# A change to a kernel

A Trainium2 kernel in raw Bass. Each change is traced through the code before it is run; then its result is given, and at the end why.

## The inputs

From the reference program:

~~~python
kernel_name = 'mk_conv_attn_hybrid_d2_conv_nchw384_r2_3d1904'
~~~

The reference program's inputs, by name, type and shape:

~~~text
x: float32 [16, 192, 32, 32]
L0_conv_ln_g: float32 [192, 32, 32]
L0_conv_ln_b: float32 [192, 32, 32]
L0_conv_wq_p: float32 [8, 24, 24]
L0_conv_bq_p: float32 [8, 24]
L0_conv_wq_d: float32 [192, 1, 3, 3]
L0_conv_bq_d: float32 [192]
L0_conv_wk_p: float32 [8, 24, 24]
L0_conv_bk_p: float32 [8, 24]
L0_conv_wk_d: float32 [192, 1, 3, 3]
L0_conv_bk_d: float32 [192]
L0_conv_wv_p: float32 [8, 24, 24]
L0_conv_bv_p: float32 [8, 24]
L0_conv_wv_d: float32 [192, 1, 3, 3]
L0_conv_bv_d: float32 [192]
L0_conv_alpha: float32 [8]
L0_conv_w_f: float32 [192, 192]
L0_conv_b_f: float32 [192]
L1_attn_W_qkv: float32 [576, 192]
L1_attn_W_proj: float32 [192, 192]
L1_attn_b_proj: float32 [192]
L1_ffn_gate_w: float32 [192, 4]
L1_ffn_gate_b: float32 [4]
L1_ffn_w1: float32 [4, 192, 768]
L1_ffn_b1: float32 [4, 768]
L1_ffn_w2: float32 [4, 768, 192]
L1_ffn_b2: float32 [4, 192]
~~~

## The kernel

This version passes the check below. Parts that the changes do not touch are left out, as marked.

~~~python
from contextlib import ExitStack
import concourse.bass as bass
from concourse import mybir
F32 = mybir.dt.float32
F32R = mybir.dt.float32r
BF16 = mybir.dt.bfloat16
I32 = mybir.dt.int32
U32 = mybir.dt.uint32
ALU = mybir.AluOpType
ACT = mybir.ActivationFunctionType
AX = mybir.AxisListType.X
NEG = -3.0e38
P = 128
BANK = 512
def hybrid_block_kernel(nc, x, ln_g, ln_b, conv_w, conv_bias_row, conv_taps, conv_bias, alpha_rows, w_f_t, b_f,
                        w_qkv_a, w_qkv_b, w_proj, w_proj_t, b_proj, gate_w_a, gate_w_b, gate_b, w1_a, w1_b, b1_t,
                        w2, b2, out):
    B, C, SH, SW = x.shape
    N = SH * SW
    NC = N // P
    HALF = C // 2
    NH, HC = conv_w.shape[1], conv_w.shape[0]
    HPH = NH // 2
    CM = conv_w.shape[2]
    PW = SW + 2
    XP = 1160
    SL = SH * PW
    TAPS = [3 * dy + dx for dy in range(3) for dx in range(3)]
    SHIFT = [PW * dy + dx for dy in range(3) for dx in range(3)]
    STACKS = [TAPS[:5], TAPS[5:]]
    KROWS = [(HC + 1) * len(s) for s in STACKS]
# ... lines 32 to 37 left out
    CB = C - P
    CE = C + E
# ... lines 40 to 45 stand in the diff
    NT = NBLK * J
    W1L = HID
    WL = 4 * W1L + J * 2 * C
    BL = J + C
    scratch = nc.dram_tensor("padded_scratch", [C, XP], F32, kind="Internal").ap()
    inside_taps = nc.dram_tensor("inside_taps", [len(TAPS), SL], F32, kind="Internal").ap()
# ... lines 52 to 56 left out
    with ExitStack() as ctx:
        base = (nc.sbuf_base + 31) // 32 * 32
        place = [0]
        def at(name, shape, dt, offset):
            return nc.alloc_sbuf_tensor_at(name, shape, dt, offset=base + offset)
# ... lines 62 to 66 left out
        def sb(name, shape, dt=F32):
            t = at(name, shape, dt, place[0])
            place[0] += size(shape, dt)
            return t
        def sb_split(name, shape):
            hi = sb(name + "_hi", shape, F32R)
            src = at(name + "_src", shape, F32, place[0])
# ... lines 74 to 77 left out
        RING = 4 * 2 * SL
        ring = [[at(f"ring{p}_{s}", [P, 2, SL], F32, (2 * p + s) * RING) for s in range(2)] for p in range(PAIRS)]
        x_sb = at("x_sb", [HALF, 2, N], F32, 2 * (PAIRS - 1) * RING)
        lng = at("lng", [HALF, 2, N], F32, 2 * PAIRS * RING)
        lnb = at("lnb", [HALF, 2, N], F32, 2 * PAIRS * RING + 4 * 2 * N)
        assert 2 * PAIRS * RING + 2 * 4 * 2 * N <= place[0]
        ident = sb("ident", [P, P])
# ... lines 85 to 98 stand in the diff
        bf_bc = sb("bf_bc", [P, CE])
        gcol = sb("gate_cols", [HALF, E])
# ... lines 101 to 112 stand in the diff
        before = sb("before", [P, E, E])
        before_k = sb("before_k", [P, NC, NC])
        opens = sb("opens", [P, NBLK // 2])
        minus_half = sb("minus_half", [P, 8])
# ... lines 117 to 125 stand in the diff
        tmv2 = sb("tmv2", [P, NC, 2])
        rstd2 = sb("rstd2", [P, 2, NC])
        mx = sb("mx", [P, NC, H])
        mx_far = sb("mx_far", [P, NC, H])
        mneg = [sb(f"mneg{g}", [P, NC, len(hs), 2], F32R) for g, hs in enumerate(GROUPS)]
# ... lines 131 to 150 left out
        R_T = place[0]
        T0 = sb("T0_hi", [P, N], F32R)
        T1 = sb("T1", [P, N], F32R)
        T2 = sb("T2_lo", [P, N], F32R)
        mrow = [at(f"mrow{g}", [2 * len(GROUPS[g]), N], F32R, R_T + 4096 * g) for g in range(3)]
# ... lines 156 to 167 stand in the diff
            return t
        gs, gx, gate, chosen, rank = (rt(name, [NC, E]) for name in "gs gx gate chosen rank".split())
        gcmp, geq = rt("gcmp", [NC, E, E]), rt("geq", [NC, E, E])
# ... lines 171 to 185 stand in the diff
        wp_src = [at(f"wp_src{i}", [P, C], F32, R + 65 * K + 768 * i) for i in range(4)]
        bp_src = at("bp_src", [P, 2], F32, R + 69 * K)
# ... lines 188 to 193 stand in the diff
        zeros = at("zeros", [P, TPC * C], F32, R + 48 * K)
# ... lines 195 to 214 left out
        def bank(b, n=1):
            return ps[:, b * BANK:(b + n) * BANK]
        def sem(name):
            return ctx.enter_context(nc.semaphore(name))
        def sems(text):
            return map(sem, text.split())
        conv_ps, qkT_ps, logit_ps, attnT_ps, mix_ps, y_ps = sems("conv_ps qkT_ps logit_ps attnT_ps mix_ps y_ps")
        lnT_ps, qk_ps, v_ps, s_ps, mT_ps, st_ps, p_used, o_ps, stat_ps, count_ps = sems(
# ... lines 223 to 241 stand in the diff
        cur_sb, bcur_sb, xT_ps, xT_hi, xT_lo, up_ps, gelu_sb, lo_sb, down_ps, acc_ps, y_acc, yrow_sb = sems(
            "cur_sb bcur_sb xT_ps xT_hi xT_lo up_ps gelu_sb lo_sb down_ps acc_ps y_acc yrow_sb")
        outT_ps, outs_sb, comb = sems("outT_ps outs_sb comb")
        xgt_ld = [sem(f"xgt_ld{n}") for n in range(3)]
        yrow_st = [sem(f"yrow_st{n}") for n in range(2)]
        got_ld = [sem(f"got_ld{n}") for n in range(2)]
        tt_ld = [sem(f"tt_ld{n}") for n in range(2)]
        out_st = [sem(f"out_st{n}") for n in range(2)]
# ... lines 250 to 252 left out
        def unpad_image(pool, i):
# ... lines 254 to 256 left out
            for h in range(2):
                nc.gpsimd.tensor_copy(xn[:, h, :].rearrange("p (a b) -> p a b", b=SW), interior(h)).then_inc(xn_flat, 1)
        def last_opened(i):
# ... lines 260 to 266 stand in the diff
            sp.dma_start(scratch.rearrange("(h p) l -> p h l", h=2), xpad[:, :, :]).then_inc(scr_w, 16)
            sp.wait_ge(scr_w, 16 * (i + 1))
            for p in range(PAIRS):
                for s, taps in enumerate(STACKS):
                    for j, tap in enumerate(taps):
                        src = scratch[2 * p * HC:2 * (p + 1) * HC, SHIFT[tap]:SHIFT[tap] + SL]
                        sp.dma_start(ring[p][s][HC * j:HC * (j + 1), :, :],
                                     src.rearrange("(h c) l -> c h l", c=HC)).then_inc(ring_ld[p], 16)
# ... lines 275 to 332 left out
        QK_ORDER = [(0, 0), (1, 0), (0, 1), (2, 0), (1, 1), (2, 1)]
# ... lines 334 to 342 left out
        COUNT_BANK = 7
        COUNT_COL = 0
# ... lines 345 to 357 left out
        LATE_USES = []
# ... lines 359 to 365 left out
        def _(sp):
# ... lines 367 to 370 left out
            sp.dma_start(wp_src[1][0:CB, :], w_proj[P:C, :]).then_inc(w_ld["proj"], 16)
            sp.dma_start(wp_src[2][0:P, :], w_proj_t[0:P, :]).then_inc(w_ld["proj"], 16)
            sp.dma_start(wp_src[3][0:CB, :], w_proj_t[P:C, :]).then_inc(w_ld["proj"], 16)
            sp.dma_start(bp_src[:, 0:1], b_proj[0:P].rearrange("(p a) -> p a", a=1)).then_inc(w_ld["proj"], 16)
# ... lines 375 to 383 stand in the diff
            sp.dma_start(ident_g[P - HALF:HALF, HALF:HALF + E], gate_w_b[0:CB, :]).then_inc(w_ld["gate"], 16)
            sp.dma_start(gw_bc[:, 0:P, :], gate_w_a.partition_broadcast(P)).then_inc(w_ld["gate"], 16)
            sp.dma_start(gw_bc[:, P:C, :], gate_w_b[0:CB, :].partition_broadcast(P)).then_inc(w_ld["gate"], 16)
            sp.wait_ge(setup_pool, 2)
            sp.dma_start(mask_scratch.rearrange("(a l) -> a l", a=1), inside[:, :]).then_inc(w_ld["inside"], 16)
            sp.wait_ge(w_ld["inside"], 16)
            for tap in TAPS:
                sp.dma_start(inside_taps[tap:tap + 1, :],
                             mask_scratch[SHIFT[tap]:SHIFT[tap] + SL].rearrange("(a l) -> a l", a=1)
# ... lines 393 to 405 stand in the diff
            sp.dma_start(wqa_src[:, :], w_qkv_a).then_inc(w_ld["qkv"], 16)
            sp.dma_start(wqb_src[:, :], w_qkv_b).then_inc(w_ld["qkv"], 16)
            sp.wait_ge(dram_written, 16 * len(TAPS))
            for p in range(PAIRS):
                for s, taps in enumerate(STACKS):
                    nt = len(taps)
# ... lines 412 to 501 left out
                sp.wait_ge(yrow_st[n], 16 * ((NBLK + 1 - n) // 2))
# ... lines 503 to 508 stand in the diff
            g.memset(wtap[1][:, :, :], 0.0).then_inc(setup_pool, 1)
            g.memset(zeros[:, :], 0.0)
            g.memset(inside[:, :], 0.0).then_inc(inside_zero, 1)
            pool.wait_ge(inside_zero, 1)
            g.memset(inside[:, 0:PW * (SH + 2)].rearrange("p (a b) -> p a b", b=PW)[:, 1:SH + 1, 1:SW + 1], 1.0
                     ).then_inc(setup_pool, 1)
# ... lines 515 to 517 left out
            g.memset(ones128[:, :], 1.0)
# ... lines 519 to 525 stand in the diff
            g.memset(nblk[:, :, :], 0.0)
            g.memset(last_blk[:, :], 0.0)
            g.memset(total_b[:, :], 0.0)
            g.iota(opens[:, :], [[BANK, NBLK // 2]], base=0, channel_multiplier=0, allow_small_or_imprecise_dtypes=True)
            g.memset(keep_q[:, :], 0.0).then_inc(setup_pool, 1)
            pool.wait_ge(setup_pool, 3)
            for m in (ident, ident_bf):
                g.affine_select(out=m[:, :], in_=m[:, :], compare_op=ALU.not_equal, fill=1.0, base=0,
                                pattern=[[-1, P]], channel_multiplier=1)
            g.affine_select(out=keep_q[:, :], in_=keep_q[:, :], compare_op=ALU.is_ge, fill=NEG, base=0,
                            pattern=[[-1, P]], channel_multiplier=1)
            g.affine_select(out=earlier[:, :], in_=earlier[:, :], compare_op=ALU.is_ge, fill=0.0, base=-1,
                            pattern=[[1, P]], channel_multiplier=-1)
            g.affine_select(out=before[:, :, :], in_=before[:, :, :], compare_op=ALU.is_ge, fill=1.0, base=0,
# ... lines 540 to 551 stand in the diff
            g.memset(KS[96:98, :, :].bitcast(F32), 1.0)
            g.iota(order_r[TP, :], [[1, NBLK]], base=0, channel_multiplier=0, allow_small_or_imprecise_dtypes=True)
            g.memset(d_expert[TP, 1:E], 1.0)
            g.memset(d_expert[TP, 0:1], float(1 - E))
            g.memset(tab_f[TP, :], float(E - 1)).then_inc(setup_pool, 1)
            pool.wait_ge(setup_pool, 6)
            def token_rstd(i, j):
                pool.wait_ge(veps, 2 * i + j + 1)
                ch = slice(TPC * j, TPC * (j + 1))
                g.tensor_tensor(rstd[:, 1, ch], rstd[:, 0, ch], minus_half[:, 0:TPC], ALU.pow).then_inc(rstd_sb, 1)
            def token_rstd2(i, j):
                pool.wait_ge(veps2, 2 * i + j + 1)
                ch = slice(TPC * j, TPC * (j + 1))
                g.tensor_tensor(rstd2[:, 1, ch], rstd2[:, 0, ch], minus_half[:, 0:TPC], ALU.pow).then_inc(rstd2_sb, 1)
            def no_later_keys(i, d):
# ... lines 567 to 569 left out
                g.affine_select(out=first, in_=first, compare_op=ALU.is_ge, fill=0.0, base=0,
                                pattern=[[0, 2], [1, P]], channel_multiplier=-1).then_inc(causal_sb, 1)
# ... lines 572 to 635 left out
        def _(dve):
            v = nc.vector
            links = [0]
            def link(ins):
                links[0] += 1
                ins.then_inc(chain, 1)
                dve.wait_ge(chain, links[0])
# ... lines 643 to 660 left out
            def gain(i, h):
                if i == 0 and h == 0:
                    dve.wait_ge(w_ld["ln"], 32)
                v.scalar_tensor_tensor(out=x_sb[:, h, :], in0=x_sb[:, h, :], scalar=img[:, 0:1],
                                       in1=lng[:, h, :], op0=ALU.subtract, op1=ALU.mult).then_inc(xg_sb, 1)
            def shift(i, h):
# ... lines 667 to 672 left out
                rows = lambda a: a.rearrange("p (a b) -> p a b", b=SW)
                v.scalar_tensor_tensor(out=interior(h), in0=rows(x_sb[:, h, :]), scalar=img[:, 5:6],
                                       in1=rows(lnb[:, h, :]), op0=ALU.mult, op1=ALU.add).then_inc(xn_sb, 1)
            for q in range(4):
                stats(0, q)
# ... lines 678 to 683 stand in the diff
            for k, rows in enumerate((P, CB)):
                v.tensor_copy(bp_row[0:rows, k, :], bp_src[0:rows, k:k + 1].to_broadcast([rows, P])
                              ).then_inc(setup_dve, 1)
            variance(0, 4)
            for h in range(2):
# ... lines 689 to 695 stand in the diff
            v.tensor_copy(w2pb[:, 0:C], bank(1)[0:CB, 0:C])
# ... lines 697 to 703 stand in the diff
                link(v.tensor_copy(hi[:, :], src[:, :]))
                link(v.tensor_tensor(lo[:, :], src[:, :], hi[:, :].bitcast(F32), ALU.subtract))
            dve.wait_ge(w_ld["gate"], 96)
            dve.wait_ge(setup_pool, 6)
            def gate_columns(of, rows):
                link(v.tensor_tensor(gtmp[0:rows, :, :], of[:, 0:C].unsqueeze(1).to_broadcast([rows, E, C]),
# ... lines 710 to 735 stand in the diff
            def channel_attention(i, f):
# ... lines 737 to 744 stand in the diff
                if k % TPC:
                    v.bn_aggr(mv[:, k - 1, :], tstat[:, k - 1, :])
                link(ins)
                if k % TPC == TPC - 1:
                    link(v.bn_aggr(mv[:, k, :], tstat[:, k, :]))
                    ch = slice(k - TPC + 1, k + 1)
                    v.tensor_scalar(veps_of[:, 0, ch], mv[:, ch, 1], 1e-5, None, ALU.add).then_inc(signal, 1)
# ... lines 752 to 766 left out
            def low_qk(i, n):
                f, nh = QK_ORDER[n]
# ... lines 769 to 937 left out
            def route(i, step):
                if step == 0:
                    gating(i)
                    second_normed(i, 0)
                if step == 1:
                    second_normed(i, 1)
                if step == 2:
                    routing(i)
                    gate_weights(i)
                if step == 3:
                    row_ranks(i)
                    open_blocks(i)
                if step == 4:
                    block_rows(i)
                    slots(i)
# ... lines 953 to 968 stand in the diff
                        token_stats(i, k - 1, y_sb, k, tmv, rstd, veps)
                    if k == TPC + 2:
                        normed(i, 0)
                token_stats(i, NC - 1, y_sb, NC, tmv, rstd, veps)
# ... lines 973 to 993 left out
                def split(n):
                    hi, lo, src = splits[n]
# ... lines 996 to 1024 left out
                    second_stats(i, k)
                for k in range(TPC, NC):
# ... lines 1027 to 1033 stand in the diff
                dve.wait_ge(gelu_sb, n + 1)
                v.tensor_tensor(g_lo[:, n % 2, :], g32[:, n % 2, :], g_hi[:, n % 2, :].bitcast(F32),
# ... lines 1036 to 1044 left out
            def answer(r, pair):
# ... lines 1046 to 1053 left out
                for tt in (2 * pair, 2 * pair + 1):
                    dve.wait_ge(y_acc, TPC * r + tt + 1)
                    ins = v.tensor_tensor(y_sb2[r % 2][:, tt, :], bank(acc_bank(r, tt))[:, C:2 * C],
# ... lines 1057 to 1087 left out
            for pair in range(2):
                answer(NBLK - 1, pair)
            for u in range(len(UNITS)):
                if finish_block(u) >= NBLK:
                    for kk, a in TERMS:
                        combine(u, kk, a)
# ... lines 1094 to 1118 stand in the diff
            def high_channels(i, j):
                for b, dst in ((4 + 2 * j, T0), (5 + 2 * j, T1)):
                    act.wait_ge(lnT_ps, 4 * i + b - 3)
                    a.activation(dst[:, BANK * j:BANK * (j + 1)], bank(b), ACT.Copy).then_inc(T_hi, 1)
            def values_out(i, k):
                act.wait_ge(v_ps, NC * i + k + 1)
                a.activation(v_sb[:, k, :], bank(4 + k % 4)[:, 0:C], ACT.Copy).then_inc(v_done, 1)
            def maxima_row(i, g, half):
                act.wait_ge(mT_ps, ND2 * i + QC * g + half + 1)
                cols = slice(BANK * half, BANK * (half + 1))
                a.activation(mrow[g][:, cols], bank(schedule(i).bank["maxima", g, half])[0:2 * len(GROUPS[g]), :],
                             ACT.Copy).then_inc(mrow_sb, 1)
                act.wait_ge(mrow_sb, ND2 * i + QC * g + half + 1)
# ... lines 1132 to 1134 left out
            def half_out(i, g, c):
                act.wait_ge(p_used, NS * i + half_done(g, c))
                half = slice(64 * c, 64 * (c + 1))
# ... lines 1138 to 1151 stand in the diff
                    if n == QK_FIRST:
                        high_channels(i, 1)
                    f, nh = QK_ORDER[n]
                    act.wait_ge(qk_ps, NQ * i + n + 1)
                    a.activation(QKh[:, f, BANK * nh:BANK * (nh + 1)], bank(n % 4), ACT.Copy).then_inc(qk_hi, 1)
# ... lines 1157 to 1216 left out
        def _(pe):
            t = nc.tensor
            pe.wait_ge(setup_pool, 5)
# ... lines 1220 to 1222 left out
            pe.wait_ge(setup_dve, 3)
            wa, wb, wta, wtb = wp_src[0], wp_src[1][0:CB, :], wp_src[2], wp_src[3][0:CB, :]
            for b, rows, la, lb in ((0, P, wa[:, 0:P], wb[:, 0:P]), (1, CB, wa[:, P:C], wb[:, P:C]),
                                    (3, P, bp_row[:, 0, :], bp_row[0:CB, 1, :])):
                t.matmul(bank(b)[0:rows, 0:C], la, wta[:, :], start=True, stop=False)
                last = t.matmul(bank(b)[0:rows, 0:C], lb, wtb, start=False, stop=True)
            last.then_inc(setup_pe, 1)
# ... lines 1230 to 1277 stand in the diff
                         start=True, stop=False, skip_group_check=True)
                t.matmul(o[:, C:CE], xn[:, 0, P * k:P * (k + 1)], gcol[:, :], start=False, stop=False,
                         skip_group_check=True)
                t.matmul(o[:, HALF:CE], xn[:, 1, P * k:P * (k + 1)], ident_g[:, :], start=False, stop=False,
                         skip_group_check=True)
                t.matmul(o[:, 0:CE], vp[:, 0, P * k:P * (k + 1)], mix[:, 0, :], start=False, stop=False,
                         skip_group_check=True)
            def last_heads(i, k):
                t.matmul(bank(k % 4)[:, 0:CE], vp[:, 1, P * k:P * (k + 1)], mix[:, 1, :], start=False, stop=True,
                         skip_group_check=True).then_inc(y_ps, 1)
            def norm_transposes(i, j):
                pe.wait_ge(xhat_sb, NC * i + TPC * (j + 1))
# ... lines 1290 to 1295 left out
            def queries_keys(i, n):
                f, nh = QK_ORDER[n]
# ... lines 1298 to 1379 left out
            def values(i, s):
# ... lines 1381 to 1389 left out
                for row0, w_of in ((0, lambda h: v_sb[:, kb, D * h:D * (h + 1)]), (64, lambda h: ones128[:, 0:D])):
                    for j, h in enumerate(GROUPS[g]):
                        last = t.matmul(bank(6 + c)[row0 + D * j:row0 + D * (j + 1), off:BANK], w_of(h),
                                        PT[:, 2 * (s % 4) + j, 0:w], start=first, stop=end,
                                        skip_group_check=True)
                last.then_inc(p_used, 1)
            def output_projection(i, k):
# ... lines 1397 to 1399 left out
                if k % TPC >= 2:
                    pe.wait_ge(o_sb, NC * i + k - 1)
                o = bank(out_bank(k))[:, 0:CE]
                t.matmul(o, aTa[:, P * k:P * (k + 1)], w2pa[:, :], start=True, stop=False)
                t.matmul(o, aTb[:, P * k:P * (k + 1)], w2pb[:, :], start=False, stop=True).then_inc(o_ps, 1)
            def counts(i):
                pe.wait_ge(rowsum_sb, i + 1)
                pe.wait_ge(o_sb, NC * (i + 1))
                o = bank(COUNT_BANK)[:, COUNT_COL:COUNT_COL + 2 * E]
                t.matmul(o[:, 0:E], earlier[:, :], rowsum[:, :], start=True, stop=True, skip_group_check=True)
# ... lines 1410 to 1437 stand in the diff
                        pe.wait_ge(y_sb, NC * i + k - 3)
# ... lines 1439 to 1560 left out
    nh, hc = a["L0_conv_bq_p"].shape
# ... lines 1562 to 1565 left out
    conv_w = per_kind([a[f"L0_conv_w{k}_p"].transpose(2, 0, 1) for k in kinds])
    conv_bias_row = per_kind([a[f"L0_conv_b{k}_p"] for k in kinds])
    conv_taps = per_kind([a[f"L0_conv_w{k}_d"].reshape(nh, hc, 9).transpose(2, 0, 1) for k in kinds])
    conv_bias = np.ascontiguousarray(per_kind([a[f"L0_conv_b{k}_d"].reshape(nh, hc) for k in kinds]).T)
    alpha_rows = np.ascontiguousarray(np.repeat(a["L0_conv_alpha"], hc).reshape(2, -1).T)
# ... lines 1571 to 1597 left out
~~~

## The check

Each version is built for the chip and then run in the instruction-level simulator with its race detector on. The run must end, and the outputs must be finite and agree with the reference within bounds. A version can fail by a data race, a semaphore race, a deadlock, NaN or inf, wrong values, a read of memory that it has not written, or a refusal by the build. The simulator fills memory that was never written with NaN and refuses most reads of bytes that still belong to an earlier tile.

## Change 1, to the kernel above

~~~diff
--- before.py
+++ after.py
@@ -40,6 +40,9 @@
     QC = N // BANK
     TPC = BANK // P
     PAIRS = NH // 2
+    W = 32
+    ROUNDS = [("pair", p) for p in range(PAIRS)] + [("values", f) for f in range(2)]
+    NR = len(ROUNDS)
     assert (N, C, CB, QC, HC * NH) == (1024, 192, 64, 2, C) and KROWS[0] <= P
     NBLK = 2 * B * N // BANK + E - 1
     OPENED = 2 * N // BANK
@@ -85,14 +88,14 @@
         slot = sb("slot", [P, 2, B * NC], U32)
         share = sb("share", [P, 2, B * NC])
         U = place[0]
-        wconv = [sb(f"wconv{s}", [P, NH, CM]) for s in range(2)]
+        wconv = [sb(f"wconv{s}", [P, NH, 3 * W]) for s in range(2)]
         wb_all = at("wb_all", [P, E, BL], F32, U)
         TAB = U + size([P, E, BL], F32)
         tab = at("tab", [1, NBLK + 1], I32, TAB)
         assert TAB + size([1, NBLK + 1], I32) <= place[0]
         wqa_hi, wqa_lo, wqa_src = sb_split("wqkv_a", [P, 3 * C])
         wqb_hi, wqb_lo, wqb_src = sb_split("wqkv_b", [P, 3 * C])
-        wf_t = sb("wf_t", [HALF, 2, CE])
+        wf_t = sb("wf_t", [2 * W, PAIRS, CE])
         w2pa = sb("wproj2_a", [P, CE])
         w2pb = sb("wproj2_b", [CB, CE])
         b2p_bc = sb("bproj2_bc", [P, CE])
@@ -101,12 +104,12 @@
         ident_g = sb("ident_gate", [HALF, HALF + E])
         gtotal = sb("gate_total", [P, E])
         gb_bc = sb("gate_b_bc", [P, E])
-        convb = sb("convb", [CM, NH])
-        ralpha = sb("ralpha", [HALF, 2])
+        convb = sb("convb", [P, NR])
+        ralpha = sb("ralpha", [P, 2])
         ident_r = sb("ident_r", [P, P], F32R)
         ident_bf = sb("ident_bf", [P, P], BF16)
         keep_q = sb("mask_rows_q", [P, P], BF16)
-        block_mask = sb("block_mask", [HALF, HALF])
+        block_mask = sb("block_mask", [P, 2 * W])
         ones_avg = sb("ones_avg", [HALF, HALF])
         earlier = sb("earlier", [P, P])
         ones128 = sb("ones128", [P, P])
@@ -117,9 +120,9 @@
         pstat = sb("pstat", [HALF, 4, 6])
         pmv = sb("pmv", [HALF, 2])
         img = sb("img", [HALF, 8])
-        lm = sb("lm", [HALF, 2, HALF])
-        mix = sb("mix", [HALF, 2, CE])
-        sm = sb("sm", [HALF, 8])
+        lm = sb("lm", [P, 2, 2 * W])
+        mix = sb("mix", [P, 2, CE])
+        sm = sb("sm", [P, 8])
         tstat = sb("tstat", [P, NC, 6])
         tmv = sb("tmv", [P, NC, 2])
         rstd = sb("rstd", [P, 2, NC])
@@ -156,12 +159,12 @@
         R = place[0]
         K = 1024
         QS = at("QS", [P, H, N], F32R, R)
-        qkt = at("qkt", [P, NC, 2, C], F32, R)
+        qkt = at("qkt", [P, NC, PAIRS, P], F32, R)
         xhat = at("xhat", [P, NC, 2 * P], F32, R)
         aTa = at("aTa", [P, N], F32, R)
         aTb = at("aTb", [CB, N], F32, R + 4 * K)
         xhat2 = at("xhat2", [P, NC, C], F32, R + 16 * K)
-        routed_at = [R + 12 * K]
+        routed_at = [R + 48 * K]
         def rt(name, shape):
             t = at(name, [P] + shape, F32, routed_at[0])
             routed_at[0] += size([P] + shape, F32)
@@ -171,15 +174,15 @@
         gsum, rowsum = rt("gsum", [NC, 4]), rt("rowsum", [E])
         cand, pick = rt("cand", [2, NC, E]), rt("pick", [2, NC])
         opened, seg = rt("opened", [E, NBLK // 2]), rt("seg", [8, E])
-        assert routed_at[0] <= R + 16 * K
-        attn_t = at("attn_t", [HALF, 2, HALF], F32, R + 22 * K)
+        assert routed_at[0] <= R + 52 * K
+        attn_t = at("attn_t", [2 * W, 2, P], F32, R + 22 * K)
         KS = at("KS", [P, H, N], F32R, R + 24 * K)
-        qkve = [at(f"qkve{s}", [CM, N], F32, R + 34 * K + 4 * K * s) for s in range(2)]
+        qk_pair = [at(f"qk_pair{s}", [P, N], F32, R_T + 4 * K * s) for s in range(2)]
         QKh = at("QKh", [P, 3, N], F32R, R + 48 * K)
         QKl = at("QKl", [P, 3, N], F32R, R + 60 * K)
         unscaled = [at(f"unscaled{g}", [P, BANK], F32, R + (48 + 2 * g) * K) for g in range(2)]
         sums = [at(f"sums{g}", [P, BANK], F32, R + (52 + 2 * g) * K) for g in range(2)]
-        vp = at("vp", [HALF, 2, N], F32, R + 54 * K)
+        vp = at("vp", [P, 2, N], F32, R + 54 * K)
         PT = at("PT", [P, 8, BANK], F32, R + 56 * K)
         A_END = R + 72 * K
         assert base + A_END <= nc.sbuf_usable_end, (base + A_END, nc.sbuf_usable_end)
@@ -188,6 +191,7 @@
         bp_row = at("bp_row", [P, 2, P], F32, R + 70 * K)
         bpb = at("bpb", [P, C], F32, R + 71 * K)
         wtap = [at(f"wtap{s}", [P, NH, CM], F32, R + 54 * K + 3 * K * s) for s in range(2)]
+        mask_wide = at("mask_wide", [P, P], F32, R + 65 * K - 512)
         inside = at("inside", [1, XP], F32, R + 60 * K)
         gw_bc = at("gate_w_bc", [P, C, E], F32, R + 51 * K)
         gtmp = at("gate_products", [P, E, C], F32, R)
@@ -223,19 +227,19 @@
             "lnT_ps qk_ps v_ps s_ps mT_ps st_ps p_used o_ps stat_ps count_ps")
         conv_sb, e_sb, mix_sb, T_hi, qk_hi, v_done, mrow_sb, p_sb, unscaled_sb, gexp_sb = sems(
             "conv_sb e_sb mix_sb T_hi qk_hi v_done mrow_sb p_sb unscaled_sb gexp_sb")
-        chain, qkT_sb, lm_sb, attn_sb, attnT_sb, y_sb, veps, xhat_sb, T_lo, qk_lo, mx_sb, mneg_sb, at_sb, o_sb = sems(
-            "chain qkT_sb lm_sb attn_sb attnT_sb y_sb veps xhat_sb T_lo qk_lo mx_sb mneg_sb at_sb o_sb")
+        chain, qkT_sb, qkT_sb2, lm_sb, attn_sb, attnT_sb, y_sb, veps, xhat_sb, T_lo, qk_lo, mx_sb, mneg_sb, at_sb, o_sb = sems(
+            "chain qkT_sb qkT_sb2 lm_sb attn_sb attnT_sb y_sb veps xhat_sb T_lo qk_lo mx_sb mneg_sb at_sb o_sb")
         veps2, xhat2_sb, gsub, rowsum_sb, count_sb, slot_sb, table_sb = sems(
             "veps2 xhat2_sb gsub rowsum_sb count_sb slot_sb table_sb")
         xstat, img_veps, xg_sb, xn_sb, xn_flat, causal_sb, rstd_sb, rstd2_sb, tb_sb, img_rstd = sems(
             "xstat img_veps xg_sb xn_sb xn_flat causal_sb rstd_sb rstd2_sb tb_sb img_rstd")
         ring_ld = [sem(f"ring_ld{p}") for p in range(PAIRS)]
-        v_dma = [sem(f"v_dma{p}") for p in range(2)]
         stack_ld = [sem(f"stack_ld{n}") for n in range(4)]
         m_ld = [[sem(f"m_ld{g}_{half}") for half in range(QC)] for g in range(len(GROUPS))]
         x_ld, scr_w, t_st, sent, cleared, dram_written = sems("x_ld scr_w t_st sent cleared dram_written")
         w_ld = {k: sem("w_ld_" + k) for k in "conv small proj qkv ln inside mask gate zero w1a w1b w2 bias".split()}
-        setup_pool, inside_zero, setup_dve, setup_pe, w_split = sems("setup_pool inside_zero setup_dve setup_pe w_split")
+        setup_pool, inside_zero, mask_rows, setup_dve, setup_pe, w_split = sems(
+            "setup_pool inside_zero mask_rows setup_dve setup_pe w_split")
         RING_LOADS = 16 * len(TAPS)
         STACK_LOADS = 16 * 6
         SENT = 16 * 2 * NC
@@ -260,7 +264,7 @@
             return min(OPENED * (i + 1) + E - 1, NBLK) - 1
         def load_image(sp, i):
             if i:
-                sp.wait_ge(conv_ps, NH * i)
+                sp.wait_ge(conv_ps, NR * i)
             sp.dma_start(x_sb[:, :, :], x[i].rearrange("(h p) a b -> p h (a b)", h=2)).then_inc(x_ld, 16)
         def load_windows(sp, i):
             sp.wait_ge(xn_sb, 2 * (i + 1))
@@ -375,9 +379,6 @@
             sp.dma_start(bp_src[0:CB, 1:2], b_proj[P:C].rearrange("(p a) -> p a", a=1)).then_inc(w_ld["proj"], 16)
             sp.dma_start(bpb[:, :], b_proj.partition_broadcast(P)).then_inc(w_ld["proj"], 16)
             sp.dma_start(bf_bc[:, 0:C], b_f.partition_broadcast(P)).then_inc(w_ld["small"], 16)
-            sp.dma_start(convb[:, :], conv_bias).then_inc(w_ld["small"], 16)
-            sp.dma_start(wf_t[:, :, 0:C], w_f_t.rearrange("(h p) o -> p h o", h=2)).then_inc(w_ld["small"], 16)
-            sp.dma_start(ralpha[:, :], alpha_rows).then_inc(w_ld["small"], 16)
             sp.dma_start(gb_bc[:, :], gate_b.partition_broadcast(P)).then_inc(w_ld["gate"], 16)
             sp.dma_start(gcol[:, :], gate_w_a[0:HALF, :]).then_inc(w_ld["gate"], 16)
             sp.dma_start(ident_g[0:P - HALF, HALF:HALF + E], gate_w_a[HALF:P, :]).then_inc(w_ld["gate"], 16)
@@ -393,13 +394,25 @@
                              ).then_inc(dram_written, 16)
             sp.dma_start(zero_rows.rearrange("(p k) c -> p (k c)", k=TPC), zeros[:, :]).then_inc(w_ld["zero"], 16)
             sp.wait_ge(setup_pool, 1)
+            for j in range(2):
+                sp.dma_start(convb[W * j:W * j + HC, 0:PAIRS], conv_bias[0:HC, j:NH:2],
+                             allow_slow_non_contiguous=True).then_inc(w_ld["small"], 16)
+                sp.dma_start(convb[W * (2 + j):W * (2 + j) + HC, 0:PAIRS], conv_bias[W:W + HC, j:NH:2],
+                             allow_slow_non_contiguous=True).then_inc(w_ld["small"], 16)
+                sp.dma_start(wf_t[W * j:W * j + HC, :, 0:C],
+                             w_f_t.rearrange("(q j d) o -> j d q o", q=PAIRS, j=2)[j]).then_inc(w_ld["small"], 16)
+            for j in range(HPH):
+                sp.dma_start(convb[W * j:W * j + HC, PAIRS:NR], conv_bias[2 * W:2 * W + HC, j:NH:HPH],
+                             allow_slow_non_contiguous=True).then_inc(w_ld["small"], 16)
+                sp.dma_start(ralpha[W * j:W * j + HC, :], alpha_rows[HC * j:HC * (j + 1), :]
+                             ).then_inc(w_ld["small"], 16)
             for s, taps in enumerate(STACKS):
                 nt = len(taps)
                 for j, tap in enumerate(taps):
-                    sp.dma_start(wconv[s][HC * j:HC * (j + 1), :, :], conv_w).then_inc(w_ld["conv"], 16)
+                    sp.dma_start(wconv[s][HC * j:HC * (j + 1), :, 0:CM], conv_w).then_inc(w_ld["conv"], 16)
                     sp.dma_start(wtap[s][HC * j:HC * (j + 1), :, :],
                                  conv_taps[tap].partition_broadcast(HC)).then_inc(w_ld["conv"], 16)
-                sp.dma_start(wconv[s][HC * nt:HC * nt + nt, :, :],
+                sp.dma_start(wconv[s][HC * nt:HC * nt + nt, :, 0:CM],
                              conv_bias_row.partition_broadcast(nt)).then_inc(w_ld["conv"], 16)
                 sp.dma_start(wtap[s][HC * nt:HC * nt + nt, :, :],
                              conv_taps[taps[0]:taps[0] + nt]).then_inc(w_ld["conv"], 16)
@@ -503,6 +516,9 @@
         @block.gpsimd
         def _(pool):
             g = nc.gpsimd
+            g.memset(convb[:, :], 0.0)
+            g.memset(wf_t[:, :, :], 0.0)
+            g.memset(ralpha[:, :], 1.0)
             g.memset(wconv[0][:, :, :], 0.0)
             g.memset(wconv[1][:, :, :], 0.0)
             g.memset(wtap[0][:, :, :], 0.0)
@@ -519,7 +535,7 @@
             g.memset(earlier[:, :], 1.0)
             g.memset(before[:, :, :], 0.0)
             g.memset(before_k[:, :, :], 0.0)
-            g.memset(block_mask[:, :], 0.0)
+            g.memset(mask_wide[:, :], 0.0)
             g.memset(ident[:, :], 0.0)
             g.memset(ident_bf[:, :], 0.0)
             g.memset(held[:, :], 0.0)
@@ -540,12 +556,15 @@
                             pattern=[[-1, E], [1, E]], channel_multiplier=0)
             g.affine_select(out=before_k[:, :, :], in_=before_k[:, :, :], compare_op=ALU.is_ge, fill=1.0, base=0,
                             pattern=[[-1, NC], [1, NC]], channel_multiplier=0)
-            bm = block_mask[:, :].rearrange("p (h c) -> p h c", c=HC)
+            bm = mask_wide[:, :].rearrange("p (h c) -> p h c", c=W)
             g.affine_select(out=bm, in_=bm, compare_op=ALU.is_ge, fill=NEG, base=0,
-                            pattern=[[-HC, HPH], [0, HC]], channel_multiplier=1).then_inc(setup_pool, 1)
+                            pattern=[[-W, P // W], [0, W]], channel_multiplier=1).then_inc(setup_pool, 1)
             pool.wait_ge(setup_pool, 4)
+            g.affine_select(out=bm, in_=bm, compare_op=ALU.is_ge, fill=NEG, base=W - 1,
+                            pattern=[[W, P // W], [0, W]], channel_multiplier=-1).then_inc(mask_rows, 1)
+            pool.wait_ge(mask_rows, 1)
             g.affine_select(out=bm, in_=bm, compare_op=ALU.is_ge, fill=NEG, base=HC - 1,
-                            pattern=[[HC, HPH], [0, HC]], channel_multiplier=-1).then_inc(setup_pool, 1)
+                            pattern=[[0, P // W], [-1, W]], channel_multiplier=0).then_inc(setup_pool, 1)
             image_rstd(pool, 0)
             pool.wait_ge(setup_pool, 5)
             pool.wait_ge(img_rstd, 1)
@@ -678,6 +697,7 @@
             partition_mean(0)
             dve.wait_ge(setup_pool, 5)
             v.tensor_copy(ident_g[:, 0:HALF], ident[0:HALF, 0:HALF])
+            v.tensor_tensor(block_mask[:, :], mask_wide[:, 0:2 * W], mask_wide[:, 2 * W:P], ALU.max)
             v.tensor_copy(ident_r[:, :], ident[:, :]).then_inc(setup_dve, 1)
             deviation(0, 4)
             dve.wait_ge(w_ld["proj"], 16 * 7)
@@ -689,7 +709,7 @@
                 gain(0, h)
             for h in range(2):
                 shift(0, h)
-            dve.wait_ge(w_ld["small"], 16 * 4)
+            dve.wait_ge(w_ld["small"], 16 * 15)
             link(v.reciprocal(ralpha[:, :], ralpha[:, :]))
             dve.wait_ge(setup_pe, 1)
             v.tensor_copy(w2pa[:, 0:C], bank(0)[:, 0:C])
@@ -697,7 +717,7 @@
             link(v.tensor_tensor(b2p_bc[:, 0:C], bank(3)[:, 0:C], bpb[:, :], ALU.add))
             dve.wait_ge(w_ld["conv"], 16 * (2 * len(TAPS) + 4))
             for s in range(2):
-                ins = v.tensor_tensor(wconv[s][:, :, :], wconv[s][:, :, :], wtap[s][:, :, :], ALU.mult)
+                ins = v.tensor_tensor(wconv[s][:, :, 0:CM], wconv[s][:, :, 0:CM], wtap[s][:, :, :], ALU.mult)
             ins.then_inc(setup_dve, 1)
             dve.wait_ge(w_ld["qkv"], 32)
             for hi, lo, src in ((wqa_hi, wqa_lo, wqa_src), (wqb_hi, wqb_lo, wqb_src)):
@@ -710,26 +730,26 @@
                                      gw_bc[0:rows, :, :].rearrange("p c e -> p e c"), ALU.mult))
                 link(v.tensor_reduce(of[:, C:CE], gtmp[0:rows, :, :], AX, ALU.add))
             def fold_gate(step):
-                if step < 2:
-                    gate_columns(wf_t[:, step, :], HALF)
+                if step == 0:
+                    for p in range(PAIRS):
+                        gate_columns(wf_t[:, p, :], 2 * W)
+                if step == 1:
+                    gate_columns(bf_bc, P)
                 if step == 2:
-                    gate_columns(bf_bc, P)
+                    gate_columns(w2pa, P)
                 if step == 3:
-                    gate_columns(w2pa, P)
+                    gate_columns(w2pb, CB)
                 if step == 4:
-                    gate_columns(w2pb, CB)
-                if step == 5:
                     gate_columns(b2p_bc, P)
                     link(v.tensor_reduce(gtotal[:, :], gw_bc[:, :, :].rearrange("p c e -> p e c"), AX, ALU.add))
-            for step in range(6):
+            for step in range(5):
                 fold_gate(step)
-            def conv_qk(i, h):
-                dve.wait_ge(qkT_ps, NH * i + h + 1)
-                src = bank(4 + h % 2).rearrange("p (k j c) -> p k j c", j=2, c=32)[:, :, :, 0:HC]
-                v.tensor_copy(qkt[:, :, :, HC * h:HC * (h + 1)], src).then_inc(qkT_sb, 1)
+            def conv_qk(i, p):
+                dve.wait_ge(qkT_ps, 2 * (PAIRS * i + p) + 1)
+                v.tensor_copy(qkt[:, 0:TPC, p, :], bank(4).rearrange("p (k c) -> p k c", c=P)).then_inc(qkT_sb, 1)
             def channel_logits(i, f):
                 dve.wait_ge(logit_ps, 2 * i + f + 1)
-                link(v.scalar_tensor_tensor(out=lm[:, f, :], in0=bank(6 + f)[0:HALF, 0:HALF],
+                link(v.scalar_tensor_tensor(out=lm[:, f, :], in0=bank(6 + f)[:, 0:2 * W],
                                             scalar=ralpha[:, f:f + 1], in1=block_mask[:, :],
                                             op0=ALU.mult, op1=ALU.add))
                 v.tensor_reduce(sm[:, f:f + 1], lm[:, f, :], AX, ALU.max, negate=True).then_inc(lm_sb, 1)
@@ -737,8 +757,9 @@
                 dve.wait_ge(e_sb, 2 * i + f + 1)
                 link(v.reciprocal(sm[:, 4 + f:5 + f], sm[:, 2 + f:3 + f]))
                 v.tensor_scalar(lm[:, f, :], lm[:, f, :], sm[:, 4 + f:5 + f], None, ALU.mult).then_inc(attn_sb, 1)
+            def transposed_attention(i, f):
                 dve.wait_ge(attnT_ps, 2 * i + f + 1)
-                v.tensor_copy(attn_t[:, f, :], bank(6 + f)[0:HALF, P:P + HALF]).then_inc(attnT_sb, 1)
+                v.tensor_copy(attn_t[:, f, :], bank(6 + f)[0:2 * W, P:2 * P]).then_inc(attnT_sb, 1)
             def token_stats(i, k, done, count, mv, veps_of, signal):
                 dve.wait_ge(done, NC * i + count)
                 ins = v.bn_stats(tstat[:, k, :], t_sb[:, k, 0:C])
@@ -953,16 +974,27 @@
                 if step == 5:
                     block_table(i)
             for i in range(B):
-                for h in range(NH):
-                    conv_qk(i, h)
-                    if h == HPH:
-                        channel_logits(i, 0)
-                    if h == HPH + 1:
-                        channel_attention(i, 0)
-                    if i:
-                        route(i - 1, h)
+                conv_qk(i, 0)
+                if i:
+                    route(i - 1, 0)
+                conv_qk(i, 1)
+                if i:
+                    route(i - 1, 1)
+                    route(i - 1, 2)
+                conv_qk(i, 2)
+                if i:
+                    route(i - 1, 3)
+                channel_logits(i, 0)
+                channel_attention(i, 0)
+                conv_qk(i, 3)
+                transposed_attention(i, 0)
+                if i:
+                    route(i - 1, 4)
                 channel_logits(i, 1)
                 channel_attention(i, 1)
+                if i:
+                    route(i - 1, 5)
+                transposed_attention(i, 1)
                 for k in range(NC):
                     channel_mixed(i, k)
                     if k:
@@ -1027,7 +1059,7 @@
                     attended(i, k)
                 for k in range(TPC, NC):
                     second_stats(i, k)
-            for step in range(NH):
+            for step in range(6):
                 route(B - 1, step)
             finish_table()
             def low_part(n):
@@ -1094,25 +1126,26 @@
         @block.scalar
         def _(act):
             a = nc.scalar
-            def conv_out(i, h):
-                act.wait_ge(conv_ps, NH * i + h + 1)
-                if h >= 2:
-                    act.wait_ge(qkT_ps, NH * i + h - 1)
-                    act.wait_ge(v_dma[h % 2], 16 * (NH * i + 2 * (h // 2)) // 2)
-                if i == 0 and h == 0:
-                    act.wait_ge(w_ld["small"], 64)
-                a.activation(qkve[h % 2][:, :], bank(2 * (h % 2), 2)[0:CM, :], ACT.Identity,
-                             bias=convb[:, h:h + 1]).then_inc(conv_sb, 1)
-                act.wait_ge(conv_sb, NH * i + h + 1)
-                act.dma_start(vp[HC * (h % HPH):HC * (h % HPH + 1), h // HPH, :],
-                              qkve[h % 2][64:64 + HC, :]).then_inc(v_dma[h % 2], 16)
+            def conv_out(i, r):
+                kind, n = ROUNDS[r]
+                act.wait_ge(conv_ps, NR * i + r + 1)
+                if kind == "pair" and n >= 2:
+                    act.wait_ge(qkT_ps, 2 * (PAIRS * i + n - 1))
+                if i == 0 and r == 0:
+                    act.wait_ge(w_ld["small"], 16 * 15)
+                dst = qk_pair[n % 2][:, :] if kind == "pair" else vp[:, n, :]
+                a.activation(dst, bank(2 * (r % 2), 2), ACT.Identity, bias=convb[:, r:r + 1]).then_inc(conv_sb, 1)
+            def conv_qk(i, p):
+                act.wait_ge(qkT_ps, 2 * (PAIRS * i + p) + 2)
+                a.activation(qkt[:, TPC:NC, p, :], bank(5).rearrange("p (k c) -> p k c", c=P), ACT.Copy
+                             ).then_inc(qkT_sb2, 1)
             def channel_exp(i, f):
                 act.wait_ge(lm_sb, 2 * i + f + 1)
                 a.activation(lm[:, f, :], lm[:, f, :], ACT.Exp, bias=sm[:, f:f + 1],
                              accum_out=sm[:, 2 + f:3 + f]).then_inc(e_sb, 1)
             def mixing(i, f):
                 act.wait_ge(mix_ps, 2 * i + f + 1)
-                a.activation(mix[:, f, :], bank(6 + f)[0:HALF, 2 * P:2 * P + CE], ACT.Copy).then_inc(mix_sb, 1)
+                a.activation(mix[:, f, :], bank(6 + f)[:, 2 * P:2 * P + CE], ACT.Copy).then_inc(mix_sb, 1)
             def gate_exp(i):
                 act.wait_ge(gsub, i + 1)
                 a.activation(gx[:, :, :], gs[:, :, :], ACT.Exp).then_inc(gexp_sb, 1)
@@ -1138,14 +1171,21 @@
                 a.activation(unscaled[g][half, :], bank(6 + c)[0:64, :], ACT.Copy)
                 a.activation(sums[g][half, :], bank(6 + c)[64:P, :], ACT.Copy).then_inc(unscaled_sb, 1)
             for i in range(B):
-                for h in range(NH):
-                    conv_out(i, h)
-                    if h == HPH + 1:
-                        channel_exp(i, 0)
-                    if i and h == 1:
-                        gate_exp(i - 1)
+                conv_out(i, 0)
+                conv_out(i, 1)
+                conv_qk(i, 0)
+                if i:
+                    gate_exp(i - 1)
+                conv_out(i, 2)
+                conv_qk(i, 1)
+                conv_out(i, 3)
+                conv_qk(i, 2)
+                channel_exp(i, 0)
+                conv_out(i, 4)
+                conv_qk(i, 3)
                 mixing(i, 0)
                 channel_exp(i, 1)
+                conv_out(i, 5)
                 mixing(i, 1)
                 high_channels(i, 0)
                 for n in range(NQ):
@@ -1230,48 +1270,60 @@
             pe.wait_ge(setup_dve, 4)
             pe.wait_ge(w_ld["mask"], 16 * 2 * PAIRS)
             pe.wait_ge(img_veps, 1)
-            def conv(i, h):
-                p = h // 2
-                if h % 2 == 0:
-                    pe.wait_ge(ring_ld[p], RING_LOADS * (i + 1))
-                if h >= 2:
-                    pe.wait_ge(conv_sb, NH * i + h - 1)
+            def conv(i, r):
+                kind, n = ROUNDS[r]
+                if kind == "pair":
+                    pe.wait_ge(ring_ld[n], RING_LOADS * (i + 1))
+                    tiles = [(2 * n + j % 2, W * (j // 2)) for j in range(4)]
+                else:
+                    tiles = [(HPH * n + j, 2 * W) for j in range(4)]
+                if r >= 2:
+                    pe.wait_ge(conv_sb, NR * i + r - 1)
                 elif i:
                     pe.wait_ge(o_sb, NC * (i - 1) + TPC)
                     pe.wait_ge(p_sb, NS * i)
                 for nh in range(QC):
                     for s in range(2):
-                        rhs = ring[p][s][0:KROWS[s], h % 2, :].rearrange(
-                            "p (a b) -> p a b", b=PW)[:, SH // QC * nh:SH // QC * (nh + 1), 0:SW]
-                        last = t.matmul(bank(2 * (h % 2) + nh)[0:CM, :], wconv[s][0:KROWS[s], h, :], rhs,
-                                        start=s == 0, stop=s == 1)
+                        for j, (h, c0) in enumerate(tiles):
+                            rhs = ring[h // 2][s][0:KROWS[s], h % 2, :].rearrange(
+                                "p (a b) -> p a b", b=PW)[:, SH // QC * nh:SH // QC * (nh + 1), 0:SW]
+                            last = t.matmul(bank(2 * (r % 2) + nh)[W * j:W * (j + 1), :],
+                                            wconv[s][0:KROWS[s], h, c0:c0 + W], rhs,
+                                            start=s == 0, stop=s == 1, skip_group_check=True)
                 last.then_inc(conv_ps, 1)
-            def conv_transposes(i, h):
-                pe.wait_ge(conv_sb, NH * i + h + 1)
-                if h >= 2:
-                    pe.wait_ge(qkT_sb, NH * i + h - 1)
-                for k in range(NC):
-                    last = t.transpose(bank(4 + h % 2)[:, 64 * k:64 * k + 56],
-                                       qkve[h % 2][0:56, P * k:P * (k + 1)], ident[0:56, 0:56])
-                last.then_inc(qkT_ps, 1)
+            def conv_transposes(i, p):
+                pe.wait_ge(conv_sb, NR * i + p + 1)
+                for half, read in enumerate((qkT_sb, qkT_sb2)):
+                    if p:
+                        pe.wait_ge(read, PAIRS * i + p)
+                    for kk in range(TPC):
+                        k = TPC * half + kk
+                        last = t.transpose(bank(4 + half)[:, P * kk:P * (kk + 1)],
+                                           qk_pair[p % 2][:, P * k:P * (k + 1)], ident[:, :])
+                    last.then_inc(qkT_ps, 1)
             def channel_products(i, f):
-                ch = slice(HALF * f, HALF * (f + 1))
                 if i and f == 0:
                     pe.wait_ge(o_sb, NC * i)
                 if i and f == 1:
                     pe.wait_ge(count_sb, i)
-                pe.wait_ge(qkT_sb, NH * i + HPH * (f + 1))
+                pe.wait_ge(qkT_sb, PAIRS * i + 2 * (f + 1))
+                pe.wait_ge(qkT_sb2, PAIRS * i + 2 * (f + 1))
                 for k in range(NC):
-                    last = t.matmul(bank(6 + f)[0:HALF, 0:HALF], qkt[:, k, 1, ch], qkt[:, k, 0, ch],
-                                    start=k == 0, stop=k == NC - 1)
+                    for j in range(2):
+                        last = t.matmul(bank(6 + f)[2 * W * j:2 * W * (j + 1), 0:2 * W], qkt[:, k, 2 * f + j, 2 * W:P],
+                                        qkt[:, k, 2 * f + j, 0:2 * W], start=k == 0, stop=k == NC - 1,
+                                        skip_group_check=True)
                 last.then_inc(logit_ps, 1)
             def attention_transpose(i, f):
                 pe.wait_ge(attn_sb, 2 * i + f + 1)
-                t.transpose(bank(6 + f)[0:HALF, P:P + HALF], lm[:, f, :], ident[0:HALF, 0:HALF]).then_inc(attnT_ps, 1)
+                t.transpose(bank(6 + f)[0:2 * W, P:2 * P], lm[:, f, :], ident[:, :]).then_inc(attnT_ps, 1)
             def mixing(i, f):
                 pe.wait_ge(attnT_sb, 2 * i + f + 1)
-                t.matmul(bank(6 + f)[0:HALF, 2 * P:2 * P + CE], attn_t[:, f, :], wf_t[:, f, :],
-                         start=True, stop=True).then_inc(mix_ps, 1)
+                for j in range(2):
+                    last = t.matmul(bank(6 + f)[2 * W * j:2 * W * (j + 1), 2 * P:2 * P + CE],
+                                    attn_t[:, f, 2 * W * j:2 * W * (j + 1)], wf_t[:, 2 * f + j, :],
+                                    start=True, stop=True, skip_group_check=True)
+                last.then_inc(mix_ps, 1)
             def input_and_first_heads(i, k):
                 o = bank(k % 4)
                 t.matmul(o[:, 0:HALF], xn[:, 0, P * k:P * (k + 1)], ident[0:HALF, 0:HALF],
@@ -1410,28 +1462,32 @@
                 t.matmul(o[:, E:2 * E], ones128[:, :], rowsum[:, :], start=True, stop=True, skip_group_check=True
                          ).then_inc(count_ps, 1)
             for i in range(B):
-                for h in range(NH):
-                    conv(i, h)
-                    if h:
-                        conv_transposes(i, h - 1)
-                    if h == HPH + 1:
-                        channel_products(i, 0)
-                    if i and h == HPH:
-                        counts(i - 1)
-                    if h == HPH + 2:
-                        attention_transpose(i, 0)
-                    if h == HPH + 3:
-                        mixing(i, 0)
-                conv_transposes(i, NH - 1)
+                conv(i, 0)
+                conv(i, 1)
+                conv_transposes(i, 0)
+                conv(i, 2)
+                conv_transposes(i, 1)
+                conv(i, 3)
+                if i:
+                    counts(i - 1)
+                conv_transposes(i, 2)
+                channel_products(i, 0)
+                conv(i, 4)
+                conv_transposes(i, 3)
+                attention_transpose(i, 0)
+                mixing(i, 0)
                 channel_products(i, 1)
+                conv(i, 5)
                 pe.wait_ge(mix_sb, 2 * i + 1)
                 pe.wait_ge(xn_flat, 2 * (i + 1))
-                for p in range(2):
-                    pe.wait_ge(v_dma[p], 16 * NH // 2 * (i + 1))
                 for k in range(4):
+                    if k % 2 == 0:
+                        pe.wait_ge(conv_sb, NR * i + 5 + k // 2)
                     input_and_first_heads(i, k)
-                attention_transpose(i, 1)
-                mixing(i, 1)
+                    if k == 0:
+                        attention_transpose(i, 1)
+                    if k == 1:
+                        mixing(i, 1)
                 pe.wait_ge(mix_sb, 2 * i + 2)
                 for k in range(NC):
                     if k >= 4:
~~~

### Trace

1. The hunks, in diff order.
   - Constants `W`, `ROUNDS`, `NR`.
   - Padded shapes for `wconv`, `wf_t`, `convb`, `ralpha`, `block_mask`, `lm`, `mix`, `sm`, `qkt`, `attn_t`, `vp`.
   - The routed tiles move from R+12K to R+48K. `qk_pair` replaces `qkve` and sits at R_T.
   - New `mask_wide` at R+65K-512.
   - `v_dma` goes; `qkT_sb2` and `mask_rows` come.
   - `load_image` counts `NR`. The bias, `wf_t` and alpha loads are split into padded rows.
   - Pool gains three memsets and a third `affine_select`. DVE builds `block_mask` and regroups `fold_gate`.
   - DVE, ACT and PE conv loops become six rounds using PSUM banks 0-3 (conv), 4-5 (transposes) and 6-7 (channel attention).

2. Constants. `ROUNDS` lists PAIRS pairs and 2 value rounds, and the loops call `conv(i, 0..5)`, so PAIRS = 4 and NH = 8. With C = 192, HC = 24 and HPH = 4. Query, key and value lie at columns 0, 32 and 64, so CM = 88. N = 1024 with PW = 34 gives SL = 1088 and largest shift 70, inside XP = 1160.

3. Do the small loads reach the waited count? There is one `bf_bc` load, then 3 × 2 in the first loop and 2 × 4 in the second: 15. DVE and ACT both wait for `16 * 15`. These loads follow `sp.wait_ge(setup_pool, 1)`, raised by the `wtap[1]` memset, which the pool issues after the `convb`, `wf_t` and `ralpha` memsets. Each Q7 core works through its own queue in order, so completion on all eight cores means the earlier memsets are done on all eight. The pad rows hold 0 or 1, and the counts agree.

4. Is every column of the wider `wconv` written? A value round reads columns 64..95. Loads and the tap product fill 0..87, while `g.memset(wconv[s][:, :, :], 0.0)` covers the full 96. Columns 88..95 are therefore zero.

5. Does the conv/transposes ring over banks hold? Round r writes banks 2(r%2) and 2(r%2)+1, and for r >= 2 waits `conv_sb >= NR*i + r - 1`, which means round r-2 was copied out. At r = 2 that is 1, and at r = 5 it is 4. The four matmuls of a bank cover partitions 32j..32j+31, separate quadrants, so each `start` clears only its own bits, as the Trainium skill's PSUM page gives it. `conv_transposes(i, p)` raises `qkT_ps` twice, so DVE waits 2p+1 and ACT 2p+2. ACT reuses `qk_pair` at pair 2 after `qkT_ps >= 2`, both halves of pair 0. Those counts close.

6. Can the engines wait in a circle? For image 0, ACT does rounds 0 and 1, then `conv_qk(0)` needs `qkT_ps` 2, which PE gives after `conv(i,1)`. PE's `conv(i,3)` needs round 1 copied, and that precedes. `channel_products(i,0)` needs two DVE and two ACT copies; ACT makes its second after `conv_out(2)`. `conv_out(4)` stands after `channel_exp(0)`, which needs DVE's logits, which need those products; PE issues them before `conv(4)`. PE's `mixing(0)` needs DVE's `transposed_attention(0)`, after `conv_qk(3)`, which PE feeds earlier. No cycle appears.

7. Does `qkt` collide with setup data? It is 8·4·128·4 = 16 KiB, R to R+16K. `gtmp` takes R to R+3K, used by DVE in setup; ACT's half starts at k = 4, R+8K. The routed tiles now sit in R+48K..R+52K, clear of `qkt`. `gw_bc` spans R+51K..R+54K, but DVE reads it in `fold_gate`, before its own routing. Some writers of the routed tiles and some readers of `unscaled` and `sums` are left out, so reuse across images is not fully traceable.

8. Where does `mask_wide` lie? It is [128, 128] F32, 512 bytes per partition, from R+65K-512 = R+66048 to R+66560. Above it, `wp_src[0]` starts at R+65K = R+66560: adjacent, no overlap. Below it, `inside = at("inside", [1, XP], F32, R + 60 * K)` starts at R+61440 and holds 1160·4 = 4640 bytes, ending at R+66080. So on partition 0, bytes R+66048..R+66079 belong to both: `inside` elements 1152..1159 and `mask_wide` columns 0..7.

9. Is that overlap ordered? The reader is `sp.dma_start(mask_scratch..., inside[:, :])`, issued after `sp.wait_ge(setup_pool, 2)`, and it reads all 1160 elements. Pool raises `setup_pool` to 2 with the interior memset of `inside`, then goes on through the memsets to `g.memset(mask_wide[:, :], 0.0)`. Between them the printed lines hold no pool wait on `w_ld["inside"]`; only SP waits for it. Lines 515 to 517 are left out.

10. Could a later wait order it? `pool.wait_ge(setup_pool, 3)` counts increments such as the `keep_q` memset, which pool raises itself, and it stands after the memset anyway. The `affine_select` instructions write the same bytes again, with only `setup_pool` and `mask_rows` in front. Neither depends on the DMA's completion. The pool and the DMA are independent agents, so the memset can land before, during or after the read.

11. Would values suffer? The tail of `inside` is zero. On partition 0, columns 0..7 of the mask stay 0 through all three selects: 0 >= 0, 31 >= 0, and 23 - c >= 0. So either order reads zeros. The hazard remains a write and a read of the same SBUF bytes that nothing orders.

12. Is the mask itself right? The selects leave 0 where p//32 equals the block and c%32 < 24. The `max` of the two halves gives [128, 64] rows matching two heads per 64 partitions, and pad columns stay at NEG. Pad rows have finite logits and `ralpha` 1, so no NaN arises there.

13. Weighing. The counts, banks and wait order close. The 32-byte overlap of `mask_wide` with `inside`, written by pool while the SP DMA may be reading, is met in setup on every run. The forecast is a data race reported there; the values alone would have come out right.

Verdict before the run: it fails with a data race (chance of passing: 7 in 100).

### Result

The version failed with a data race.

~~~text
RaceCondition: Single-core race (core 0)
READ(inside_173) without proper synchronization with prior op WRITE(mask_wide_172) which is Pool instruction #22, but this READ is only synchronized with Pool instructions through #14. The current op is SDMA packets on HWDGE queue of SP (qSPDynamicHW) engines 0 (#17 on engine 0).
Prior Instruction I-2090 :  PL Memset out=[dt.float32@mask_wide_172_set:[[128, 128], [1, 128]]] mode=Const constant=0 
Current Instruction I-224 :  SP DMACopy wait:S[setup_pool]>=2 out=[dt.float32@inside_scratch_set:[[1160, 1], [1, 1160]]] in=[dt.float32@inside_173_set:[[1160, 1], [1, 1160]]] queue=qSPDynamicHW mode=Copy oob_is_err=True cce_op=AluOpType.bypass single_packet=False ant_dge_precooked=True  update:S[w_ld_inside]+=16
~~~

## Trying a fix

Steps 8 to 10 found this fault. The message's prior op, Pool #22, is the `mask_wide` memset; the current read is the SP DMA of `inside`, which `setup_pool` >= 2 orders only behind Pool #14. The shared 32 bytes need separate places: 256 bytes stand unused below `inside`.

~~~diff
--- before.py
+++ after.py
@@ -193,5 +193,5 @@
         wtap = [at(f"wtap{s}", [P, NH, CM], F32, R + 54 * K + 3 * K * s) for s in range(2)]
         mask_wide = at("mask_wide", [P, P], F32, R + 65 * K - 512)
-        inside = at("inside", [1, XP], F32, R + 60 * K)
+        inside = at("inside", [1, XP], F32, R + 60 * K - 256)
         gw_bc = at("gate_w_bc", [P, C, E], F32, R + 51 * K)
         gtmp = at("gate_products", [P, E, C], F32, R)
~~~

`wtap[1]` ends at R+57K+2816 = R+61184, where `inside` now starts; its 4640 bytes end at R+65824, 224 bytes below `mask_wide`. No count changes. The new bytes also lie in `QKh`, but its writer comes after the mask loads that follow `w_ld["inside"]`, as for `vp`. What remains is a left-out tile in the gap, or a second race behind the first; both look less likely than a pass. Chance of passing: 82 in 100.

The patched version passed the check.

The run confirms that `inside` at R+60K-256 clears the race, and the patched version met no second fault; it was not run on a chip. The patch cures the fault: the two tiles share no byte, no wait is added and no overlap or part of the change is given up. The claim that the 256 bytes were unused rests on the printed placements, with CM = 88 taken from step 2. R+68K to R+69K is another printed gap, for `mask_wide`.

## Why change 1 failed

The rule comes from the message: a read must be synchronised with a write to the same bytes. Before the change no `mask_wide` lay over the tail of `inside`, so the DMA needed no order against it.

By the code, only the checker objects: the shared bytes hold zero before the memset, and the memset and all three `affine_select` passes write zero there, so a chip's DMA should read zero in either order (not run).

The trace in hindsight. The forecast was right. Step 8 decided it with the 32-byte overlap, and steps 9 and 10 showed that nothing orders the two accesses. Step 11's finding that both orders read zero also stands.

Two details are wrong, and neither touches the verdict. Step 3 says that the small loads follow `sp.wait_ge(setup_pool, 1)`, but the `bf_bc` load is issued before that wait; none of the three new memsets writes `bf_bc`, so nothing rested on it. Step 5 counts four matmuls to a bank, where the loops over `s` and `j` issue eight, two in each of four quadrants; its conclusion about `start` stands.

Step 7 takes the 3K sizes of `gtmp` and `gw_bc`, which need E = 4, without a printed line that gives E, and it leaves image-to-image reuse to left-out lines. Step 9 notes that lines 515 to 517 are left out; the race report shows that no ordering stood there. The patched version passed, so its run does not contradict the cycles and counts closed in steps 3 to 6.

To carry over. When a change places a new buffer at a hand-computed offset, add up the byte ends of the neighbours on both sides, one-partition tiles included, and check which wait orders any shared byte.
